# A change to a kernel

A Trainium2 kernel in raw Bass. Each change is traced through the code before it is run; then its result is given, and at the end why.

## The inputs

The reference program's inputs, by name, type and shape:

~~~text
L0_attn_hidden_states: float32 [2, 1024, 256]
L0_attn_Wx: float32 [128, 256]
L0_attn_bx: float32 [128]
L0_attn_Wz: float32 [512, 256]
L0_attn_bz: float32 [512]
L0_attn_conv_w: float32 [512, 1, 4]
L0_attn_conv_b: float32 [512]
L0_attn_WB: float32 [128, 256]
L0_attn_WC: float32 [512, 256]
L0_attn_Wdt_down: float32 [128, 256]
L0_attn_Wdt: float32 [512, 128]
L0_attn_bdt: float32 [512]
L0_attn_A_log: float32 [512, 16]
L0_attn_D: float32 [512]
L0_attn_Wout: float32 [256, 512]
L0_attn_bout: float32 [256]
L0_ffn_gate_kernel: float32 [256, 8]
L0_ffn_w0_kernel: float32 [8, 256, 512]
L0_ffn_w1_kernel: float32 [8, 256, 512]
L0_ffn_wo_kernel: float32 [8, 512, 256]
L0_c: float32 [2, 256]
L0_wmod: float32 [256, 1536]
~~~

## The kernel

This version passes the check below. Parts that the changes do not touch are left out, as marked.

~~~python
import itertools
from contextlib import ExitStack
import numpy as np
import concourse.bass as bass
from concourse import mybir
F32 = mybir.dt.float32
BF16 = mybir.dt.bfloat16
U32 = mybir.dt.uint32
I32 = mybir.dt.int32
ALU = mybir.AluOpType
ACT = mybir.ActivationFunctionType
AX = mybir.AxisListType
P = 128
NB = 2
L = 1024
DM = 256
DIN = 512
DXB = 128
DS = 16
DC = 4
NE = 8
MLP = 512
T = NB * L
NT = T // P
NTB = L // P
KD = DM // P
CH = DIN // P
HF = 512
BLK = P // DS
NG = NB * CH
GS = NG * DS
HC = P // DS
HB = P // (DIN // DXB) // DS
PARTS = 3
KM = MLP // P
LAG = 4
RC = 4
HR = 4
PR = 2
SHARED = (2, 6, 10, 14)
OWN = DS - len(SHARED)
NS = (2 * T - NE) // P + NE
EPS = 1e-5
XW = DM + 5
BX, CB, BDT, DD, BZ, CW, AL = 0, CH, 2 * CH, 3 * CH, 4 * CH, 5 * CH, 5 * CH + CH * DC
NCOL = AL + DIN // BLK
CI8, CIS, CYW, CTRI = P, P + NE, P + NE + NS, P + NE + NS + 2 * P - BLK
SPAIRS = (NS - 3) // 2
RT = T + P
XR = NE * RT + 8 * P
NQ = 4
TQ = NT // NQ
NX = NS - NE
assert NS % 2 and NS - T * 2 // P <= 8
def adaln_mamba_moe(nc, x, cols, rows, consts, sels, cT, wmod, wx, wz, wB, wC, wdd, wdt, wout, gate, w0, w1, wo, out):
    ctx = ExitStack()
    with ctx:
        def sb(name, shape, dt=F32):
            return ctx.enter_context(nc.sbuf_tensor(name, shape, dt))
        def sem(name):
            return ctx.enter_context(nc.semaphore(name))
        xs_dram = nc.dram_tensor("expert_in_scratch", (XR, XW), F32, kind="Internal").ap()
        rows_dram = nc.dram_tensor("mod_rows_scratch", (NB, 4 * DM), F32, kind="Internal").ap()
        B_dram = nc.dram_tensor("B_parts_scratch", (NG, PARTS, 32, L), BF16, kind="Internal").ap()
        A_dram = nc.dram_tensor("A_scratch", (DIN, DS), F32, kind="Internal").ap()
        C_dram = nc.dram_tensor("C_scratch", (NB * DIN, L), F32, kind="Internal").ap()
        du_dram = nc.dram_tensor("du_scratch", (NG, P, L), F32, kind="Internal").ap()
        PS = ctx.enter_context(nc.psum_tensor("PS", [P, 8, HF], F32))
        x_tok = sb("x_tok", [P, NT, DM])
        hT = sb("hT", [P, KD, T])
        uT = sb("uT", [P, NB * CH, L])
# ... lines 72 to 106 left out
        Y = sb("Y", [P, NB * CH * L])
        POOL = 2 * NE * KD * MLP + NT * XW
        pool = sb("pool", [P, POOL])
        def carve(area, size):
            at = [0]
            def take(n, dt=F32):
                words = n if dt is not BF16 else n // 2
                a = area[:, at[0]:at[0] + words]
                at[0] += words
                assert at[0] <= size, at[0]
                return a if dt is F32 else a.bitcast(dt)
            return take
# ... lines 119 to 150 left out
        szT = Y[:, :].rearrange("p (g n) -> p g n", n=L)
# ... lines 152 to 214 left out
        B_hi, B_rest, B_mid, B_lo = (sem(n) for n in ("B_hi", "B_rest", "B_mid", "B_lo"))
        B_out, C_out = sem("B_out"), [sem("C_out0"), sem("C_out1")]
        c_over, passed = sem("c_over"), sem("passed")
        sel_done, stk_free = sem("sel_done"), sem("stk_free")
        stk_in, crep_in = [sem("stk_in0"), sem("stk_in1")], [sem(f"crep_in{h}") for h in range(RC)]
        brep_mm, exp_done, dbu_done, ud_done = sem("brep_mm"), sem("exp_done"), sem("dbu_done"), sem("ud_done")
        spread_in, shared_done = sem("spread_in"), sem("shared_done")
        scan_done, prod_done, ysum_done, yev_done = sem("scan_done"), sem("prod_done"), sem("ysum_done"), sem("yev_done")
        d_done, zero_rows, xs_zeroed, z_mm, sz_done = (sem(n) for n in ("d_done", "zero_rows", "xs_zeroed", "z_mm", "sz_done"))
        folded, gated, bout_done = (sem(n) for n in ("folded", "gated", "bout_done"))
        regated = sem("regated")
        o_mm, x2_step, stat2_done, aggr2_done, rstd2_done, centred = (
            sem(n) for n in ("o_mm", "x2_step", "stat2_done", "aggr2_done", "rstd2_done", "centred"))
        h2_rows, h2_mm, h2_done, g_mm = (sem(n) for n in ("h2_rows", "h2_mm", "h2_done", "g_mm"))
        route_step, gap_done, ex_done, max_done, index_done, picked, rank_mm, rank_read, count_mm = (
            sem(n) for n in ("route_step", "gap_done", "ex_done", "max_done", "index_done", "picked", "rank_mm", "rank_read", "count_mm"))
        w01_in, wo_in, sent, xg_in = sem("w01_in"), sem("wo_in"), [sem(f"sent{q}") for q in range(NQ)], [sem("xg_in0"), sem("xg_in1")]
        xT_mm, xT_done, h0_mm, h01_mm, sil_done, inter_done = (sem(n) for n in ("xT_mm", "xT_done", "h0_mm", "h01_mm", "sil_done", "inter_done"))
        iT_mm, iT_done, oe_mm, yo_done = (sem(n) for n in ("iT_mm", "iT_done", "oe_mm", "yo_done"))
# ... lines 234 to 238 left out
        def o_bank(t):
            return (4, 5)[t] if t < 2 else (t - 2) % 4
        def by_place(rows):
            return rows.rearrange("(h b) n -> b h n", h=HC)
        def owned_to(k):
            return k - shared_to(k)
        def shared_to(k):
            return sum(j < k for j in SHARED)
        def pair(bank):
            return PS[:, bank:bank + 2, :].rearrange("p a n -> p (a n)")
        x_dram = x.rearrange("(t p) n -> p t n", p=P)
# ... lines 250 to 252 left out
        def _(sp):
            wmod_rows = wmod.rearrange("(k p) n -> p k n", p=P)
            def x_rows(q):
                sp.dma_start(x_tok[:, 4 * q:4 * q + 4, :], x_dram[:, 4 * q:4 * q + 4, :]).then_inc(x_in[q], 16)
# ... lines 257 to 285 left out
            sp.dma_start(grow[:, :, :, :].rearrange("p b i n -> p (b i n)"),
                         rows_dram.rearrange("b n -> (b n)").unsqueeze(0).broadcast_to([P, NB * 4 * DM])).then_inc(grow_in, 16)
            def C_to_dram(b, c):
                sp.wait_ge(C_copied, b * CH + c + 2)
                sp.dma_start(C_dram[b * DIN + c * P:b * DIN + c * P + P, :], C_st[:, c % 2, :]).then_inc(C_out[c % 2], 16)
            def taps_of(c):
                for k in range(DC):
                    sp.dma_start(taps[P // DC * k:P // DC * (k + 1), c % 2, :],
                                 x_pad[P // CH * c:P // CH * (c + 1), k:k + L]).then_inc(taps_in[c % 2], 16)
            def du_to_dram(g):
                sp.wait_ge(du_made, g + 1)
                sp.dma_start(du_dram[g], du_st[g % 2]).then_inc(du_out[g % 2], 16)
# ... lines 298 to 313 left out
            def B_of(g2, r):
                sp.dma_start(stk[0:PARTS * 32, r, :],
                             B_dram[bass.ds(g2 * 2 + r, 1)].rearrange("g a i n -> (g a i) n")).then_inc(stk_in[r], 16)
            def du_of(g2, r):
                sp.dma_start(du[:, r, :], du_dram[bass.ds(g2 * 2 + r, 1)].rearrange("g p n -> (g p) n")).then_inc(du_in[r], 16)
            sp.wait_ge(z_mm, 1)
            sp.wait_ge(B_out, 16 * CH * (1 + NB))
# ... lines 321 to 329 left out
            def emptied(n):
                first = n * RT if n < NE else NE * RT + (n - NE) * P
                sp.dma_start(xs_dram[first:first + P, :], zrow[:, :]).then_inc(xs_zeroed, 16)
            sp.sem_inc(prod_done, RC)
            def w0_of(e):
                sp.wait_ge(exp_done, DS * (e + 1))
                sp.dma_start(w0_sb[:, e], w0[e].rearrange("(k p) n -> p k n", p=P)).then_inc(w01_in, 16)
            def C_of(g2, last):
                for r in range(2):
                    for k in range(DS):
# ... lines 340 to 342 left out
                        sp.dma_start(crep[k % RC],
                                     C_dram.rearrange("(h s) n -> h s n", s=DS)[bass.ds((g2 * 2 + r) * HC, HC), k, :]
                                     .unsqueeze(0).broadcast_to([DS, HC, L])).then_inc(crep_in[k % RC], 16)
                        if last and k % 2:
                            emptied(r * NE + k // 2)
# ... lines 348 to 357 left out
            sp.wait_ge(z_mm, CH)
            with sp.Fori(0, NG // 2 - 1) as g2:
                C_of(g2, False)
            C_of(NG // 2 - 1, True)
            sp.wait_ge(ysum_done, RC + NG * DS)
            w0_of(NG - 2)
            w0_of(NG - 1)
            for e in range(NE):
                sp.dma_start(w1_sb[:, e], w1[e].rearrange("(k p) n -> p k n", p=P)).then_inc(w01_in, 16)
            sp.wait_ge(gated, NG)
            for e in range(NE):
                sp.dma_start(wo_sb[:, e], wo[e].rearrange("(k p) n -> p k n", p=P)).then_inc(wo_in, 16)
            for q in range(NQ):
                tiles = slice(TQ * q, TQ * q + TQ)
                sp.wait_ge(x2_step, TQ * q + TQ)
                sp.dma_start(out_dram[:, tiles, :], x_tok[:, tiles, :]).then_inc(x2_out, 16)
            def rows_in(first, r):
                sp.dma_start(xg[:, r, :], xs_dram[bass.ds(first, P), :]).then_inc(xg_in[r], 16)
            sp.wait_ge(o_mm, NT)
            sp.wait_ge(ready_known, 1)
# ... lines 378 to 390 left out
            def row_of(slot):
                return sp.value_load(rtab[0:1, bass.ds(slot, 1)], min_val=0, max_val=XR - P)
# ... lines 393 to 403 left out
        def _(pe):
# ... lines 405 to 442 left out
                def project(bank, k_chunks, w, rhs, done):
                    for half in range(2):
                        for k in range(k_chunks):
                            m = pe.matmul(PS[:, bank + half, :], w(k), rhs(k, half), start=k == 0, stop=k == k_chunks - 1)
                    m.then_inc(done, 1)
                def h_cols(k, half):
                    return hT[:, k, bass.ds(b * L + half * HF, HF)]
                def x_of():
                    pe.wait_ge(h_done, NB * 4)
                    pe.wait_ge(u_done, b * CH + 2)
                    project(2, KD, lambda k: wx_sb[:, k, :], h_cols, x_mm)
                def conv(c):
                    pe.wait_ge(taps_in[c % 2], b * (64 * CH // 2) + (16 + 64 * (c // 2 + 1)))
                    pe.wait_ge(u_done, b * CH + (c + 1))
                    if c == 1:
                        pe.wait_ge(xpad_done, b + 1)
                    project(2 * (c % 2), 1, lambda k: w_conv[:, c, :],
                            lambda k, half: taps[:, c % 2, HF * half:HF * half + HF], conv_mm)
                def dd_of():
                    pe.wait_ge(dt_free, b * CH + 1)
                    project(4, KD, lambda k: wdd_sb[:, k, :], h_cols, six_mm)
                def B_of():
                    pe.wait_ge(C_copied, b * CH + 1)
                    project(6, KD, lambda k: wB_sb[:, k, :], h_cols, six_mm)
                def dt_of(c):
                    pe.wait_ge(dt_free, b * CH + (c + 1))
                    if c == 0:
                        pe.wait_ge(placed_w, 1)
                    project(4, 1, lambda k: wdt_sb[:, P * c:P * c + P],
                            lambda k, half: dtd[:, HF * half:HF * half + HF], dt_mm)
                def C_of(c):
                    if c == 0:
                        pe.wait_ge(wC_in, 16)
                        pe.wait_ge(six_copied, b * 2 + 2)
                    else:
                        pe.wait_ge(C_copied, b * CH + (c + 1))
                    project(6, KD, lambda k: wC_sb[:, k, P * c:P * c + P], h_cols, C_mm)
# ... lines 480 to 499 left out
            def z_of(n, bank):
                b, c = n // CH, n % CH
                pe.wait_ge(sz_done, n + 1)
                project(bank, KD, lambda k: wz_sb[:, k, P * c:P * c + P],
                        lambda k, half: hT[:, k, b * L + half * HF:b * L + half * HF + HF], z_mm)
# ... lines 505 to 526 left out
            def back(g2, r, k):
                if k == 0:
                    pe.wait_ge(yev_done, g2 * 2 + (r + 1))
                    pe.wait_ge(ud_done, g2 * 2 + (r + 1))
                    for half in range(2):
                        pe.matmul(PS[:, 6 + half, :], ident[:, :],
                                  uT[:, bass.ds(g2 * 2 + r, 1), HF * half:HF * half + HF].rearrange("p c n -> p (c n)"),
                                  start=True, stop=False)
                pe.wait_ge(prod_done, g2 * (2 * DS) + (r * DS + k + 1 + RC))
                for half in range(2):
                    m = pe.matmul(PS[:, 6 + half, :], ident[:, :], prod[:, k % PR, HF * half:HF * half + HF],
                                  start=False, stop=k == DS - 1)
                m.then_inc(ysum_done, 1)
            def outward_y(t):
                b, at = t // NTB, t % NTB * P
                if t == 0:
                    pe.wait_ge(folded, 2)
                    pe.wait_ge(gated, CH)
                    pe.wait_ge(dbu_done, 1 + NG * OWN)
                    pe.wait_ge(spread_in, NG * len(SHARED))
                if t in (2, 4):
                    pe.wait_ge(scan_done, 2 + NG * DS - (t == 2))
                if t == NTB:
                    pe.wait_ge(gated, CH * NB)
                if t >= 6:
                    pe.wait_ge(x2_step, t - 3)
                for k in range(CH):
                    m = pe.matmul(PS[:, o_bank(t), 0:DM], uT[:, b * CH + k, at:at + P], (wout0, wout_sb)[b][:, k, :],
                                  start=k == 0, stop=k == CH - 1)
                m.then_inc(o_mm, 1)
            def blocks_of(g2, last):
                for r in range(2):
                    for k in range(DS):
# ... lines 560 to 581 left out
            def turn_h2(t):
                pe.wait_ge(h2_rows, t + 1)
                if t >= 2:
                    pe.wait_ge(h2_done, t - 1)
                for k in range(KD):
                    m = pe.transpose(PS[:, 4 + t % 2, P * k:P * k + P], h2row[:, t, P * k:P * k + P], ident[:, :])
                m.then_inc(h2_mm, 1)
            def logits(t):
                q, i = t // TQ, t % TQ
                pe.wait_ge(h2_done, t + 1)
                if q >= 2 and i == 0:
                    pe.wait_ge(rank_read, q - 1)
                for k in range(KD):
                    m = pe.matmul(PS[:, 6 + q % 2, NE * i:NE * i + NE], h2s[:, t % 2, k, :], gate_sb[:, k, :],
                                  start=k == 0, stop=k == KD - 1)
                m.then_inc(g_mm, 1)
            def ranks(q):
                pe.wait_ge(picked, q + 1)
                for i in range(TQ + (q in (NQ // 2 - 1, NQ - 1))):
                    to = PS[:, 6 + q % 2, P + NE * i:P + NE * i + NE]
                    parts = [(ones, ohs[:, TQ * q + j, :]) for j in range(i)]
                    if q:
                        parts.append((ones, sums[:, q, :]))
                    if i < TQ:
                        parts.append((tri, ohs[:, TQ * q + i, :]))
                    for n, (w, rhs) in enumerate(parts):
                        m = pe.matmul(to, w, rhs, start=n == 0, stop=n == len(parts) - 1)
                m.then_inc(rank_mm, 1)
            def scored(q):
                first = TQ * q
                turn_h2(first)
                for t in range(first + 1, first + TQ):
                    turn_h2(t)
                    logits(t - 1)
                logits(first + TQ - 1)
# ... lines 617 to 630 left out
            def turn(s2, r):
                pe.wait_ge(xg_in[r], s2 * 16 + 16)
                pe.wait_ge(xT_done, s2 * 2 + (r + 1))
                for k in range(KD):
                    m = pe.transpose(PS[:, 0, P * k:P * k + P], xg[:, r, P * k:P * k + P], ident[:, :])
                m.then_inc(xT_mm, 1)
            def expert_of(s2, r):
                return pe.value_load(etab[0:1, bass.ds(s2 * 2 + r, 1)], min_val=0, max_val=NE - 1)
            def hidden(s2, r, e=None):
                if e is None:
                    e = expert_of(s2, r)
                pe.wait_ge(xT_done, s2 * 2 + (r + 2))
                pe.wait_ge(inter_done, s2 * 2 + (r + 1))
                for bank, w, ready in ((2 + 2 * r, w0_sb, h0_mm), (3 + 2 * r, w1_sb, h01_mm)):
                    for k in range(KD):
                        m = pe.matmul(PS[:, bank, :], xgT[:, r, k, :],
                                      w[:, bass.ds(e, 1), k, :].rearrange("p e n -> p (e n)"), start=k == 0, stop=k == KD - 1)
                    m.then_inc(ready, 1)
            def turn_inter(s2, r):
                pe.wait_ge(inter_done, s2 * 2 + (r + 3))
                pe.wait_ge(iT_done, s2 * 2 + (r + 1))
                for k in range(KM):
                    m = pe.transpose(PS[:, 1, P * k:P * k + P], inter[:, r, P * k:P * k + P], ident[:, :])
                m.then_inc(iT_mm, 1)
            def outward(s2, r):
                e = expert_of(s2, r)
                pe.wait_ge(iT_done, s2 * 2 + (r + 2))
                pe.wait_ge(yo_done, s2 * 2 + (r + 1))
                for k in range(KM):
                    m = pe.matmul(PS[:, 6 + r, 0:DM], intT[:, r, k, :],
                                  wo_sb[:, bass.ds(e, 1), k, :].rearrange("p e n -> p (e n)"), start=k == 0, stop=k == KM - 1)
                m.then_inc(oe_mm, 1)
# ... lines 663 to 689 left out
        def _(act):
# ... lines 691 to 703 left out
            for c in range(CH):
                act.dma_start(bx_rows[HB * DS * c:HB * DS * c + HB * DS, :],
                              cols[:, BX + c:BX + c + 1].rearrange("(h i s) n -> h i s n", h=HB, s=DS)[:, 0],
                              allow_slow_non_contiguous=True).then_inc(bx_in, 16)
            act.wait_ge(w_conv_mm, 1)
            act.activation(w_conv, PS[:, 2, :].rearrange("p (c m) -> p c m", c=CH), ACT.Copy).then_inc(w_conv_done, 1)
            act.wait_ge(mod_step, 2)
            def decay_rates():
                act.wait_ge(acol_in, 16 * CH)
                for n in range(NB):
                    act.activation(negA[:, n, :], acol[:, :, :].rearrange("p c s -> p (c s)"), ACT.Exp).then_inc(col_done, 1)
            def place_columns(dst, src):
                act.activation(dst.rearrange("p (t b h) -> p t b h", b=DS, h=HC),
                               src.rearrange("p (t h b) -> p t b h", b=DS, h=HC), ACT.Copy).then_inc(placed_w, 1)
            for b in range(NB):
                if b:
# ... lines 720 to 731 left out
            with act.Fori(0, NB) as b:
                def padded():
                    act.wait_ge(x_mm, b + 1)
                    for r in range(2):
                        act.wait_ge(taps_in[r], b * (64 * CH // 2) + 16)
                    act.activation(x_pad[:, DC - 1:DC - 1 + L], pair(2), ACT.Identity, bias=bx_rows[:, :]).then_inc(xpad_done, 1)
                def silu_u(c):
                    act.wait_ge(conv_mm, b * CH + (c + 3))
                    act.activation(uT[:, bass.ds(b * CH + c, 1), :], pair(2 * (c % 2)).unsqueeze(1), ACT.Silu,
                                   bias=col[:, CB + c:CB + c + 1]).then_inc(u_done, 1)
                def softplus_in(c):
                    act.wait_ge(dt_mm, b * CH + (c + 1))
                    act.wait_ge(sp_min, b * CH + (c + 1))
                    act.activation(spa[:, c % 2, :], pair(4), ACT.Abs, bias=bdt2[:, c:c + 1]).then_inc(sp_abs, 1)
                    act.activation(delta[:, bass.ds(b * CH + c, 1), :], pair(4).unsqueeze(1),
                                   ACT.Relu, bias=bdt2[:, c:c + 1]).then_inc(dt_free, 1)
                    act.wait_ge(sp_abs, b * CH + (c + 1))
                    act.activation(spa[:, c % 2, :], spa[:, c % 2, :], ACT.Exp, scale=-1.0).then_inc(sp_exp, 1)
                def ln_w(c):
                    act.wait_ge(sp_w, b * CH + (c + 1))
                    act.activation(spl[:, c % 2, :], spw[:, c % 2, :], ACT.Ln).then_inc(sp_ln, 1)
                act.wait_ge(six_mm, b * 2 + 1)
                act.activation(dtd, pair(4), ACT.Copy).then_inc(six_copied, 1)
                padded()
                softplus_in(0)
                act.wait_ge(six_copied, b * 2 + 2)
                act.activation(B_parts[:, 0, :], B_st, ACT.Copy).then_inc(B_hi, 1)
                softplus_in(1)
                act.wait_ge(B_rest, b + 1)
                act.activation(B_parts[:, 1, :], B_st, ACT.Copy).then_inc(B_mid, 1)
                ln_w(0)
                ln_w(1)
# ... lines 764 to 773 left out
            def spread_rows():
                act.wait_ge(sels_in, 16)
                for j in range(HB):
                    act.activation(sel[0:PARTS * 32].rearrange("p s (b j q) -> p j s b q", j=HB, b=DS)[:, j],
                                   state_rows[0:PARTS * 32, DS * j:DS * j + DS].unsqueeze(2).unsqueeze(3)
                                   .broadcast_to([PARTS * 32, DS, DS, HC // HB]), ACT.Copy).then_inc(sel_done, 1)
            for n in range(NG - 2):
                act.wait_ge(z_mm, n + 1)
                act.activation(szT[:, n, :], pair(2 * (n % 2)), ACT.Silu, bias=col[:, BZ + n % CH:BZ + n % CH + 1]).then_inc(sz_done, 1)
                if n == 1:
                    spread_rows()
# ... lines 785 to 791 left out
            def decays(g2, r, k):
                n = r * DS + k
                act.wait_ge(scan_done, g2 * (2 * DS) + (n + 1))
                act.activation(pair(2 * (k % 2)).unsqueeze(1),
                               delta[:, bass.ds(g2 * 2 + r, 1), :], ACT.Exp,
                               scale=decay[:, bass.ds(g2 * (2 * DS) + n, 1)]).then_inc(exp_done, 1)
            def spread_B(g2, r, k):
                act.wait_ge(brep_mm, g2 * (2 * DS) + (r * DS + k + 1))
                act.activation(spread[:, :], pair(4), ACT.Copy).then_inc(spread_in, 1)
            def leave(g2, r):
                act.wait_ge(ysum_done, g2 * (2 * DS) + ((r + 1) * DS + RC))
                act.sem_inc(passed, 1)
                act.activation(uT[:, bass.ds(g2 * 2 + r, 1), :], pair(6).unsqueeze(1),
                               ACT.Copy).then_inc(yev_done, 1)
            def skip(g2, r):
                chunk = uT[:, bass.ds(g2 * 2 + r, 1), :]
                act.activation(chunk, chunk, ACT.Copy, scale=Dcol[:, bass.ds(g2 * 2 + r, 1)]).then_inc(ud_done, 1)
            def keep_z(n):
                act.wait_ge(z_mm, n + 1)
                if n == NG - 1:
                    act.wait_ge(du_out[1], 16 * (NG // 2))
                act.activation(szT[:, n, :], pair(6), ACT.Identity, bias=col[:, BZ + n % CH:BZ + n % CH + 1]).then_inc(sz_done, 1)
            def late_silu():
                act.wait_ge(sz_done, 2 + NG)
                act.activation(szT[:, NG - 2:NG, :], szT[:, NG - 2:NG, :], ACT.Silu).then_inc(sz_done, 1)
            def decays_of(g2, first):
                for r in range(2):
                    for k in range(DS):
                        decays(g2, r, k)
                        if first and r == 0 and k == 0:
                            keep_z(NG - 2)
                        if first and r == 0 and k == LAG - 1:
                            keep_z(NG - 1)
                        if first and r == 1 and k == DS // 2:
                            late_silu()
                        if k == 1:
                            skip(g2, r)
                        if k + 1 in SHARED:
                            spread_B(g2, r, k + 1)
                        if k == LAG - 1 and not (first and r == 0):
                            leave(g2 - (1 - r), 1 - r)
            decays_of(0, True)
            with act.Fori(1, NG // 2) as g2:
                decays_of(g2, False)
            leave(NG // 2 - 1, 1)
            def take_h2(t):
                act.wait_ge(h2_mm, t + 1)
                if t >= 2:
                    act.wait_ge(g_mm, t - 1)
                act.activation(h2s[:, t % 2], PS[:, 4 + t % 2, 0:DM].rearrange("p (k n) -> p k n", k=KD), ACT.Copy).then_inc(h2_done, 1)
            def gap_exp(q):
                tiles = slice(TQ * q, TQ * q + TQ)
                act.wait_ge(gap_done, q + 1)
                act.activation(w12[:, 1, tiles], w12[:, 0, tiles], ACT.Exp).then_inc(ex_done, 1)
# ... lines 846 to 849 left out
            def take_rows(s2, r):
                act.wait_ge(xT_mm, s2 * 2 + (r + 1))
                act.wait_ge(h01_mm, s2 * 2 + (r + 1))
                act.activation(xgT[:, r], PS[:, 0, 0:DM].rearrange("p (k n) -> p k n", k=KD),
                               ACT.Copy).then_inc(xT_done, 1)
            def silu_h(s2, r):
                act.wait_ge(h0_mm, s2 * 2 + (r + 1))
                act.wait_ge(inter_done, s2 * 2 + (r + 1))
                act.activation(sil[:, r, :], PS[:, 2 + 2 * r, :], ACT.Silu).then_inc(sil_done, 1)
# ... lines 859 to 862 left out
            def tail(e):
                first = act.value_load(tail_row[0:1, e:e + 1], min_val=0, max_val=XR - P)
                act.dma_start(xs_dram[bass.ds(first, P), :], zrow[:, :]).then_inc(tails_out, 16)
            act.wait_ge(tails_known, 1)
            for s2 in range(2):
# ... lines 868 to 880 left out
        def _(dve):
            dve.wait_ge(ident_by_in, 16)
            dve.tensor_reduce(heads, ident_by.rearrange("p (h i s) -> p h s i", h=HB, s=DS), AX.X, ALU.add).then_inc(heads_done, 1)
            def measured_x(q):
                dve.wait_ge(x_in[q], 16)
                for t in range(4 * q, 4 * q + 4):
                    dve.bn_stats(stat[:, t, :], x_tok[:, t, :]).then_inc(stat_done, 1)
            def gathered_x(b):
                for t in range(NTB * b, NTB * b + NTB):
                    dve.wait_ge(stat_done, t + 1)
                    dve.bn_aggr(mv[:, t, :], stat[:, t, :]).then_inc(aggr_done, 1)
            def normal_x(b):
                dve.wait_ge(rstd_done, b * 2 + 2)
                for j in range(2):
                    if b:
                        dve.wait_ge(turned, (b - 1) * 2 + (j + 1))
                    for t in range(4):
                        at = b * NTB + (4 * j + t)
                        dve.tensor_scalar(xn[:, j, t, :], x_tok[:, at, :], mv[:, at, 0:1],
                                          rstd[:, at:at + 1], ALU.subtract, ALU.mult).then_inc(xn_done, 1)
# ... lines 901 to 903 left out
            dve.tensor_tensor(conv_by.rearrange("p c (k r) -> p (c k) r", k=DC),
                              heads.rearrange("p h s -> p (h s)").unsqueeze(1).broadcast_to([P, CH * DC, HB * DS]),
                              col[:, CW:CW + CH * DC].unsqueeze(2).broadcast_to([P, CH * DC, HB * DS]), ALU.mult).then_inc(conv_by_done, 1)
            measured_x(1)
            gathered_x(0)
# ... lines 909 to 948 left out
            with dve.Fori(0, NB) as b:
                def one_plus(c):
                    dve.wait_ge(sp_exp, b * CH + (c + 1))
                    dve.tensor_scalar(spw[:, c % 2, :], spa[:, c % 2, :], 1.0, None, ALU.add).then_inc(sp_w, 1)
                def rounding(c):
                    dve.wait_ge(sp_ln, b * CH + (c + 1))
                    dve.scalar_tensor_tensor(spw[:, c % 2, :], spw[:, c % 2, :], -1.0, spa[:, c % 2, :],
                                             ALU.add, ALU.subtract).then_inc(sp_k, 1)
                def delta_of(c):
                    dve.wait_ge(sp_k, b * CH + (c + 1))
                    dve.tensor_tensor(spl[:, c % 2, :], spl[:, c % 2, :], spw[:, c % 2, :], ALU.subtract).then_inc(sp_sub, 1)
                    dve.wait_ge(sp_sub, b * CH + (c + 1))
                    dve.tensor_tensor(spl[:, c % 2, :], spl[:, c % 2, :], spa[:, c % 2, :], ALU.min).then_inc(sp_min, 1)
                    dve.wait_ge(sp_min, b * CH + (c + 3))
                    dve.wait_ge(dt_free, b * CH + (c + 2))
                    chunk = delta[:, bass.ds(b * CH + c, 1), :]
                    dve.tensor_tensor(chunk, spl[:, c % 2:c % 2 + 1, :], chunk, ALU.add).then_inc(delta_done, 1)
                def copy_C(c):
                    dve.wait_ge(C_mm, b * CH + (c + 1))
                    dve.wait_ge(C_out[c % 2], b * 32 + 16 * (c // 2 + 1))
                    dve.tensor_copy(C_st[:, c % 2, :], pair(6)).then_inc(C_copied, 1)
                one_plus(0)
                dve.wait_ge(six_mm, b * 2 + 2)
                dve.wait_ge(B_out, (b + 1) * (16 * CH))
                dve.tensor_copy(B_st, pair(6)).then_inc(six_copied, 1)
                dve.wait_ge(B_hi, b + 1)
                dve.tensor_tensor(B_st, B_st, B_parts[:, 0, :], ALU.subtract).then_inc(B_rest, 1)
# ... lines 976 to 994 left out
            ga = [grow[:, b, 0, :].unsqueeze(1) for b in range(NB)]
            dve.tensor_tensor(wout0[:, :, :], wout_sb[:, :, :], ga[0].broadcast_to([P, CH, DM]), ALU.mult).then_inc(folded, 1)
            dve.wait_ge(folded, 1)
            dve.tensor_tensor(wout_sb[:, :, :], wout_sb[:, :, :], ga[1].broadcast_to([P, CH, DM]), ALU.mult).then_inc(folded, 1)
            dve.wait_ge(folded, 2)
            for b in range(NB):
                mine = x_tok[:, NTB * b:NTB * b + NTB, :]
                dve.tensor_tensor(grow[:, b, 0, :], grow[:, b, 0, :], row, ALU.mult).then_inc(bout_done, 1)
                dve.wait_ge(bout_done, 2 * b + 1)
                dve.tensor_tensor(mine, mine, ga[b].broadcast_to([P, NTB, DM]), ALU.add).then_inc(bout_done, 1)
            def drive(g2, r, k):
                n = r * DS + k
                if k == 0:
                    dve.wait_ge(du_in[r], g2 * 16 + 16)
                dve.wait_ge(brep_mm, g2 * (2 * DS) + (n + 1))
                dve.wait_ge(scan_done, g2 * (2 * DS) + n)
                dve.tensor_tensor(dbu_of[owned_to(k) % 3], pair(4), du[:, r, :], ALU.mult).then_inc(dbu_done, 1)
            def scan(g2, r, k):
                n = r * DS + k
                dve.wait_ge(exp_done, g2 * (2 * DS) + (n + 1))
                if k in SHARED:
                    driven = spread[:, :]
                    dve.wait_ge(shared_done, g2 * (2 * len(SHARED)) + (r * len(SHARED) + shared_to(k) + 1))
                else:
                    driven = dbu_of[owned_to(k) % 3]
                    dve.wait_ge(dbu_done, g2 * (2 * OWN) + (r * OWN + owned_to(k) + 2))
                dve.wait_ge(prod_done, g2 * (2 * DS) + (n + RC - HR + 1))
                dve.tensor_tensor_scan(hst[:, k % HR, :], pair(2 * (k % 2)), driven, 0.0,
                                       ALU.mult, ALU.add).then_inc(scan_done, 1)
            def driven_of(g2, last):
                for r in range(2):
                    for k in range(1, DS):
                        if k not in SHARED:
                            drive(g2, r, k)
                        scan(g2, r, k - 1)
                    if r == 0 or not last:
                        drive(g2 + r, 1 - r, 0)
                    scan(g2, r, DS - 1)
            drive(0, 0, 0)
            with dve.Fori(0, NG // 2 - 1) as g2:
                driven_of(g2, False)
            driven_of(NG // 2 - 1, True)
            route = [0]
            def step(ins):
                ins.then_inc(route_step, 1)
                route[0] += 1
            def settled():
                dve.wait_ge(route_step, route[0])
            def route_tables():
                dve.wait_ge(prod_done, RC + NG * DS)
                step(dve.tensor_copy(tri, tri_f[:, :]))
                step(dve.memset(ones, 1.0))
                step(dve.memset(onef, 1.0))
                step(dve.tensor_scalar(e_rows, iota8[:, :], float(RT), None, ALU.mult))
                step(dve.tensor_copy(ef[:, 0:NE], iota8[:, :]))
                step(dve.tensor_copy(etab[:, 0:NE], iota8[:, :]))
            def added_y(t):
                dve.wait_ge(o_mm, t + 1)
                dve.tensor_tensor(x_tok[:, t, :], PS[:, o_bank(t), 0:DM], x_tok[:, t, :], ALU.add).then_inc(x2_step, 1)
            def measured(t):
                dve.wait_ge(x2_step, t + 1)
                dve.bn_stats(stat[:, t, :], x_tok[:, t, :]).then_inc(stat2_done, 1)
            def gathered(t):
                dve.wait_ge(stat2_done, t + 1)
                dve.bn_aggr(mv[:, t, :], stat[:, t, :]).then_inc(aggr2_done, 1)
            def centre(t):
                if t >= TQ:
                    dve.wait_ge(h2_rows, t - TQ + 1)
                dve.wait_ge(aggr2_done, t + 1)
                dve.scalar_tensor_tensor(x2n[:, t % TQ, :], x_tok[:, t, :], mv[:, t, 0:1], grow[:, t // NTB, 2, :],
                                         ALU.subtract, ALU.mult).then_inc(centred, 1)
            def h2_of(t):
                dve.wait_ge(centred, t + 1)
                dve.wait_ge(rstd2_done, 2 * (t // TQ) + 2)
                dve.scalar_tensor_tensor(h2row[:, t, 0:DM], x2n[:, t % TQ, :], rstd[:, t:t + 1], grow[:, t // NTB, 3, :],
                                         ALU.mult, ALU.add).then_inc(h2_rows, 1)
# ... lines 1071 to 1097 left out
            def weights(q):
                tiles = slice(TQ * q, TQ * q + TQ)
                dve.wait_ge(ex_done, q + 1)
                step(dve.tensor_scalar(w12[:, 2, tiles], w12[:, 1, tiles], 1.0, None, ALU.add))
                step(dve.tensor_copy(h2row[:, tiles, DM + 2], idx2[:, q, 0, :]))
                settled()
                step(dve.reciprocal(w12[:, 2, tiles], w12[:, 2, tiles]))
                settled()
                step(dve.tensor_tensor(h2row[:, tiles, DM + 4], w12[:, 1, tiles], w12[:, 2, tiles], ALU.mult))
                settled()
                step(dve.tensor_tensor(h2row[:, tiles, DM + 3], w12[:, 2, tiles], h2row[:, tiles, DM + 4], ALU.subtract))
# ... lines 1109 to 1118 left out
                settled()
                step(dve.tensor_copy(posu[:, :, tiles], posf[:, q]))
                settled()
                dve.sem_inc(placed, 1)
                if q == NQ // 2 - 1:
                    step(dve.tensor_scalar(late, PS[:, 6 + q % 2, P + TQ * NE:P + TQ * NE + NE], float(P), 1.0,
                                           ALU.is_lt, ALU.add))
                    settled()
                    dve.tensor_copy(ready[:, :], late).then_inc(ready_known, 1)
            def gate_y(c):
                dve.wait_ge(yev_done, 1 + c + 1)
                dve.tensor_tensor(uT[:, c, :], uT[:, c, :], szT[:, c, :], ALU.mult).then_inc(gated, 1)
            def residual(q):
                first = TQ * q
                added_y(first)
                for t in range(first + 1, first + TQ):
                    added_y(t)
                    measured(t - 1)
                measured(first + TQ - 1)
                for t in range(first, first + TQ):
                    gathered(t)
            def normal_h2(q):
                for t in range(TQ * q, TQ * q + TQ):
                    centre(t)
                if q == 0:
                    dve.wait_ge(ysum_done, RC + NG * DS)
                for t in range(TQ * q, TQ * q + TQ):
                    h2_of(t)
            residual(0)
            route_tables()
            normal_h2(0)
            gate_y(NG - 1)
            for t in (TQ, TQ + 1):
                added_y(t)
            for t in (TQ, TQ + 1):
                measured(t)
            pick(0)
            weights(0)
            place_of(0)
            added_y(TQ + 2)
            added_y(TQ + 3)
# ... lines 1160 to 1199 left out
            def gate_h(s2, r):
                dve.wait_ge(sil_done, s2 * 2 + (r + 1))
                dve.wait_ge(h01_mm, s2 * 2 + (r + 3))
                dve.wait_ge(iT_mm, s2 * 2 + (r + 1))
                dve.tensor_tensor(inter[:, r, :], sil[:, r, :], PS[:, 3 + 2 * r, :], ALU.mult).then_inc(inter_done, 1)
            def take_inter(s2, r):
                dve.wait_ge(iT_mm, s2 * 2 + (r + 3))
                dve.wait_ge(oe_mm, s2 * 2 + (r + 1))
                dve.tensor_copy(intT[:, r].rearrange("p k n -> p (k n)"), PS[:, 1, :]).then_inc(iT_done, 1)
            def noted_of(s2, r):
                slot = bass.ds(s2 * 2 + r, 1)
                dve.wait_ge(xg_in[r], s2 * 16 + 16)
                dve.tensor_scalar(wsel[:, slot], xg[:, r, DM + 2:DM + 3], ef[:, slot], xg[:, r, DM + 3:DM + 4],
                                  ALU.is_equal, ALU.mult).then_inc(meta_done, 1)
                dve.tensor_copy(btab[:, slot], xg[:, r, DM + 1:DM + 2]).then_inc(meta_done, 1)
                dve.tensor_scalar(ptab[:, slot], xg[:, r, DM:DM + 1], -1.0, float(T), ALU.mult, ALU.add).then_inc(meta_done, 1)
                dve.wait_ge(meta_done, s2 * 8 + (4 * r + 1))
                dve.tensor_tensor(wtab[:, slot], wsel[:, slot], xg[:, r, DM + 4:DM + 5], ALU.add).then_inc(meta_done, 1)
            def leave(s2, r):
                slot = bass.ds(s2 * 2 + r, 1)
                dve.wait_ge(meta_done, s2 * 8 + 4 * (r + 1))
                dve.wait_ge(yo_done, s2 * 2 + (r + 1))
                dve.scalar_tensor_tensor(gsel[:, r, :], grow[:, 1, 1, :], btab[:, slot], grow[:, 0, 1, :],
                                         ALU.mult, ALU.add).then_inc(gsel_done, 1)
                dve.wait_ge(gsel_done, s2 * 2 + (r + 1))
                dve.wait_ge(oe_mm, s2 * 2 + (r + 3))
                dve.wait_ge(yo_free, s2 * 2 + (r + 1))
                dve.scalar_tensor_tensor(yo[:, r, :], PS[:, 6 + r, 0:DM], wtab[:, slot], gsel[:, r, :],
                                         ALU.mult, ALU.mult).then_inc(yo_done, 1)
# ... lines 1229 to 1252 left out
        def _(gp):
# ... lines 1254 to 1261 left out
            for g in range(NG):
# ... lines 1263 to 1266 left out
                if g >= 2:
                    gp.wait_ge(du_out[g % 2], 16 * (g // 2))
                gp.tensor_tensor(du_st[g % 2], delta[:, g, :], uT[:, g, :], ALU.mult).then_inc(du_made, 1)
            def weigh(g2, r, k):
                n = r * DS + k
                gp.wait_ge(scan_done, g2 * (2 * DS) + (n + 3))
                gp.wait_ge(crep_in[k % RC], g2 * (2 * DS // RC * 16) + (n // RC + 1) * 16)
                gp.wait_ge(ysum_done, g2 * (2 * DS) + (n + RC - PR + 1))
                gp.tensor_tensor(prod[:, k % PR, :], hst[:, k % HR, :], crep[k % RC], ALU.mult).then_inc(prod_done, 1)
            def gate_y(g2, r):
                chunk = bass.ds(g2 * 2 + r, 1)
                gp.wait_ge(yev_done, g2 * 2 + (r + 2))
                gp.sem_inc(passed, 1)
                gp.tensor_tensor(uT[:, chunk, :], uT[:, chunk, :], szT[:, chunk, :], ALU.mult).then_inc(gated, 1)
            def weighed_of(g2, first):
                for r in range(2):
                    for k in range(DS):
                        if k + 2 in SHARED:
                            share(g2, r, k + 2)
                        weigh(g2, r, k)
                        if k == RC + 2 and not (first and r == 0):
                            gate_y(g2 - (1 - r), 1 - r)
            def share(g2, r, k):
                gp.wait_ge(du_in[r], g2 * 16 + 16)
                gp.wait_ge(spread_in, g2 * (2 * len(SHARED)) + (r * len(SHARED) + shared_to(k) + 1))
                gp.tensor_tensor(spread[:, :], spread[:, :], du[:, r, :], ALU.mult).then_inc(shared_done, 1)
            gp.sem_inc(ysum_done, RC)
            weighed_of(0, True)
            with gp.Fori(1, NG // 2) as g2:
                weighed_of(g2, False)
            def rstd_of(q):
                tiles = slice(TQ * q, TQ * q + TQ)
                gp.wait_ge(aggr2_done, TQ * q + TQ)
                gp.tensor_scalar(rstd[:, tiles], mv[:, tiles, 1], EPS, None, ALU.add).then_inc(rstd2_done, 1)
                gp.wait_ge(rstd2_done, 2 * q + 1)
                gp.tensor_tensor(rstd[:, tiles], rstd[:, tiles], nhalf[:, tiles], ALU.pow).then_inc(rstd2_done, 1)
            def send(q, part):
                for t, i in list(itertools.product(range(TQ * q, TQ * q + TQ), range(2)))[part]:
                    gp.indirect_dma_start(out=xs_dram, out_offset=bass.IndirectOffsetOnAxis(ap=posu[:, i, t:t + 1], axis=0),
                                          in_=h2row[:, t, :], in_offset=None).then_inc(sent[q], 16)
            rstd_of(0)
            gp.wait_ge(ysum_done, RC + NG * DS)
            gp.memset(h2row[:, 0:NTB, DM + 1], 0.0)
            gp.memset(h2row[:, NTB:NT, DM + 1], 1.0).then_inc(noted, 1)
# ... lines 1311 to 1340 left out
def kernel(**inputs):
# ... lines 1342 to 1347 left out
    def by_channel(v):
        v = v.reshape(CH, P, -1)
        return v.transpose(1, 0, 2).reshape(P, -1)
    def repeated(v):
        v = v.reshape(DXB // DS, 1, DS, -1)
        return _np.broadcast_to(v, (DXB // DS, DIN // DXB, DS, v.shape[-1])).reshape(DIN, -1)
# ... lines 1354 to 1376 left out
    for name, v in arrays.items():
        v = _np.ascontiguousarray(v)
        feeds[f"in_{name}"] = v
        args.append(nc.dram_tensor(f"in_{name}", v.shape, _mybir.dt.from_np(v.dtype), kind="ExternalInput").ap())
    args.append(nc.dram_tensor("out", (T, DM), _mybir.dt.float32, kind="ExternalOutput").ap())
# ... lines 1382 to 1385 left out
~~~

## The check

Each version is built for the chip and then run in the instruction-level simulator with its race detector on. The run must end, and the outputs must be finite and agree with the reference within bounds. A version can fail by a data race, a semaphore race, a deadlock, NaN or inf, wrong values, a read of memory that it has not written, or a refusal by the build. The simulator fills memory that was never written with NaN and refuses most reads of bytes that still belong to an earlier tile.

## Change 1, to the kernel above

~~~diff
--- before.py
+++ after.py
@@ -221,7 +221,7 @@
         spread_in, shared_done = sem("spread_in"), sem("shared_done")
         scan_done, prod_done, ysum_done, yev_done = sem("scan_done"), sem("prod_done"), sem("ysum_done"), sem("yev_done")
         d_done, zero_rows, xs_zeroed, z_mm, sz_done = (sem(n) for n in ("d_done", "zero_rows", "xs_zeroed", "z_mm", "sz_done"))
-        folded, gated, bout_done = (sem(n) for n in ("folded", "gated", "bout_done"))
+        folded, bout_done = (sem(n) for n in ("folded", "bout_done"))
         regated = sem("regated")
         o_mm, x2_step, stat2_done, aggr2_done, rstd2_done, centred = (
             sem(n) for n in ("o_mm", "x2_step", "stat2_done", "aggr2_done", "rstd2_done", "centred"))
@@ -364,7 +364,7 @@
             w0_of(NG - 1)
             for e in range(NE):
                 sp.dma_start(w1_sb[:, e], w1[e].rearrange("(k p) n -> p k n", p=P)).then_inc(w01_in, 16)
-            sp.wait_ge(gated, NG)
+            sp.wait_ge(yev_done, 1 + NG)
             for e in range(NE):
                 sp.dma_start(wo_sb[:, e], wo[e].rearrange("(k p) n -> p k n", p=P)).then_inc(wo_in, 16)
             for q in range(NQ):
@@ -541,13 +541,13 @@
                 b, at = t // NTB, t % NTB * P
                 if t == 0:
                     pe.wait_ge(folded, 2)
-                    pe.wait_ge(gated, CH)
+                    pe.wait_ge(yev_done, 1 + CH)
                     pe.wait_ge(dbu_done, 1 + NG * OWN)
                     pe.wait_ge(spread_in, NG * len(SHARED))
                 if t in (2, 4):
                     pe.wait_ge(scan_done, 2 + NG * DS - (t == 2))
                 if t == NTB:
-                    pe.wait_ge(gated, CH * NB)
+                    pe.wait_ge(yev_done, 1 + CH * NB)
                 if t >= 6:
                     pe.wait_ge(x2_step, t - 3)
                 for k in range(CH):
@@ -798,11 +798,6 @@
             def spread_B(g2, r, k):
                 act.wait_ge(brep_mm, g2 * (2 * DS) + (r * DS + k + 1))
                 act.activation(spread[:, :], pair(4), ACT.Copy).then_inc(spread_in, 1)
-            def leave(g2, r):
-                act.wait_ge(ysum_done, g2 * (2 * DS) + ((r + 1) * DS + RC))
-                act.sem_inc(passed, 1)
-                act.activation(uT[:, bass.ds(g2 * 2 + r, 1), :], pair(6).unsqueeze(1),
-                               ACT.Copy).then_inc(yev_done, 1)
             def skip(g2, r):
                 chunk = uT[:, bass.ds(g2 * 2 + r, 1), :]
                 act.activation(chunk, chunk, ACT.Copy, scale=Dcol[:, bass.ds(g2 * 2 + r, 1)]).then_inc(ud_done, 1)
@@ -828,12 +823,9 @@
                             skip(g2, r)
                         if k + 1 in SHARED:
                             spread_B(g2, r, k + 1)
-                        if k == LAG - 1 and not (first and r == 0):
-                            leave(g2 - (1 - r), 1 - r)
             decays_of(0, True)
             with act.Fori(1, NG // 2) as g2:
                 decays_of(g2, False)
-            leave(NG // 2 - 1, 1)
             def take_h2(t):
                 act.wait_ge(h2_mm, t + 1)
                 if t >= 2:
@@ -1021,19 +1013,26 @@
                 dve.wait_ge(prod_done, g2 * (2 * DS) + (n + RC - HR + 1))
                 dve.tensor_tensor_scan(hst[:, k % HR, :], pair(2 * (k % 2)), driven, 0.0,
                                        ALU.mult, ALU.add).then_inc(scan_done, 1)
-            def driven_of(g2, last):
+            def leave(g2, r):
+                chunk = bass.ds(g2 * 2 + r, 1)
+                dve.wait_ge(ysum_done, g2 * (2 * DS) + ((r + 1) * DS + RC))
+                dve.tensor_tensor(uT[:, chunk, :], pair(6).unsqueeze(1), szT[:, chunk, :], ALU.mult).then_inc(yev_done, 1)
+            def driven_of(g2, first, last):
                 for r in range(2):
                     for k in range(1, DS):
                         if k not in SHARED:
                             drive(g2, r, k)
+                        if k == LAG and not (first and r == 0):
+                            leave(g2 - (1 - r), 1 - r)
                         scan(g2, r, k - 1)
                     if r == 0 or not last:
                         drive(g2 + r, 1 - r, 0)
                     scan(g2, r, DS - 1)
             drive(0, 0, 0)
-            with dve.Fori(0, NG // 2 - 1) as g2:
-                driven_of(g2, False)
-            driven_of(NG // 2 - 1, True)
+            driven_of(0, True, False)
+            with dve.Fori(1, NG // 2 - 1) as g2:
+                driven_of(g2, False, False)
+            driven_of(NG // 2 - 1, False, True)
             route = [0]
             def step(ins):
                 ins.then_inc(route_step, 1)
@@ -1125,9 +1124,8 @@
                                            ALU.is_lt, ALU.add))
                     settled()
                     dve.tensor_copy(ready[:, :], late).then_inc(ready_known, 1)
-            def gate_y(c):
-                dve.wait_ge(yev_done, 1 + c + 1)
-                dve.tensor_tensor(uT[:, c, :], uT[:, c, :], szT[:, c, :], ALU.mult).then_inc(gated, 1)
+            def leave_last():
+                leave(NG // 2 - 1, 1)
             def residual(q):
                 first = TQ * q
                 added_y(first)
@@ -1147,7 +1145,7 @@
             residual(0)
             route_tables()
             normal_h2(0)
-            gate_y(NG - 1)
+            leave_last()
             for t in (TQ, TQ + 1):
                 added_y(t)
             for t in (TQ, TQ + 1):
@@ -1273,27 +1271,19 @@
                 gp.wait_ge(crep_in[k % RC], g2 * (2 * DS // RC * 16) + (n // RC + 1) * 16)
                 gp.wait_ge(ysum_done, g2 * (2 * DS) + (n + RC - PR + 1))
                 gp.tensor_tensor(prod[:, k % PR, :], hst[:, k % HR, :], crep[k % RC], ALU.mult).then_inc(prod_done, 1)
-            def gate_y(g2, r):
-                chunk = bass.ds(g2 * 2 + r, 1)
-                gp.wait_ge(yev_done, g2 * 2 + (r + 2))
-                gp.sem_inc(passed, 1)
-                gp.tensor_tensor(uT[:, chunk, :], uT[:, chunk, :], szT[:, chunk, :], ALU.mult).then_inc(gated, 1)
-            def weighed_of(g2, first):
+            def weighed_of(g2):
                 for r in range(2):
                     for k in range(DS):
                         if k + 2 in SHARED:
                             share(g2, r, k + 2)
                         weigh(g2, r, k)
-                        if k == RC + 2 and not (first and r == 0):
-                            gate_y(g2 - (1 - r), 1 - r)
             def share(g2, r, k):
                 gp.wait_ge(du_in[r], g2 * 16 + 16)
                 gp.wait_ge(spread_in, g2 * (2 * len(SHARED)) + (r * len(SHARED) + shared_to(k) + 1))
                 gp.tensor_tensor(spread[:, :], spread[:, :], du[:, r, :], ALU.mult).then_inc(shared_done, 1)
             gp.sem_inc(ysum_done, RC)
-            weighed_of(0, True)
-            with gp.Fori(1, NG // 2) as g2:
-                weighed_of(g2, False)
+            with gp.Fori(0, NG // 2) as g2:
+                weighed_of(g2)
             def rstd_of(q):
                 tiles = slice(TQ * q, TQ * q + TQ)
                 gp.wait_ge(aggr2_done, TQ * q + TQ)
~~~

### Trace

1. Inventory, in the diff's order.
- Semaphore `gated` is no longer declared.
- SP: the `wo_sb` load waits `yev_done >= 1 + NG`.
- PE `outward_y`: t == 0 waits `yev_done >= 1 + CH`, and t == NTB waits `1 + CH * NB`.
- ACT: `leave` is removed with its three call forms. It held a `ysum_done` wait, a `passed` increment, and the read of banks 6 and 7 into `uT`.
- DVE: a new `leave` multiplies `pair(6)` by `szT[chunk]` into `uT[chunk]` and increments `yev_done`. It is called at `k == LAG`. The first block pair is peeled out of the loop, which becomes `Fori(1, NG // 2 - 1)`.
- DVE: `leave_last()` stands where `gate_y(NG - 1)` stood.
- GpSimd: `gate_y` and its `passed` increment are removed, and the loop is `Fori(0, NG // 2)`.

2. Is `gated` still named anywhere? The printed users were SP, PE, DVE `gate_y` and GpSimd `gate_y`, and all are changed. `passed` stays declared, and no printed line waits on it. Nothing is left dangling in the printed text.

3. Operand legality of `dve.tensor_tensor(uT[:, chunk, :], pair(6).unsqueeze(1), szT[:, chunk, :], ALU.mult)`. The shapes are [128,1,1024] three times. One input is in PSUM and one in SBUF, and the output is fp32 in SBUF. The Trainium skill's PSUM page allows a VectorE instruction one tensor input from PSUM, so this is legal. No new buffer is allocated.

4. Counts of `yev_done`. `back(0,0,0)` waits for 1, so one increment precedes the blocks; its line is left out. Block g = g2*2+r then makes it g+2. PE at t = 0 waits 5, which is blocks 0..3 (batch 0). At t = 8 it waits 9, which is all eight blocks. SP also waits 9. Could DVE's first increment stand in for the initial one? `leave(0,0)` waits `ysum_done >= 20`, and PE reaches that only after `back(0,0,0)` has passed its wait for 1. The increments are ordered.

5. DVE loop trips. `driven_of(0, True, False)` calls `leave(0,0)` at r=1, k=4 only. Trips g2 = 1 and 2 call `leave(g2-1,1)` at r=0 and `leave(g2,0)` at r=1. The last, g2 = 3, calls `leave(2,1)` and `leave(3,0)`. That is seven blocks, 0..6, and `leave_last` is `leave(3,1)`, block 7. The wait values: `leave(0,0)` 20, `leave(0,1)` 36, `leave(3,1)` 3*32+32+4 = 132 = RC + NG*DS. Each block leaves once.

6. Can the in-loop `leave` deadlock? At r=1, k=4 of g2=0, DVE has issued `drive(0,1,4)` and scans through n = 18. For `ysum_done` 20 the product n = 15 is needed.
- `weigh` waits `scan_done >= 18`. With the two initial counts implied by `2 + NG * DS`, that is scan 15, which is done.
- It also waits `ysum_done >= 18`, which is back 13.
- `share(0,1,2)` follows weigh 15 on GpSimd, and scan 18 already needed it, so product 15 is issued before DVE arrives.

PE then needs back 15. The next block's `back(...,0)` waits for this leave, while `drive(0,1,4)` needs `brep_mm` of front 4. This closes only if front 4 precedes that back. `blocks_of` is partly left out, and no printed line shows otherwise. No cycle is established.

7. Is `szT` ready for DVE? Chunks 0..5 are written by ACT before its decays. The late Silu of chunks 6 and 7 comes at r=1, k=8 of the first pair. DVE's scans wait on `exp_done` from later ACT instructions: `leave(3,0)` follows scan n = 18 of g2 = 3, which waits `exp_done >= 115`. ScalarE's queue is strict FIFO, and those exps come after the Silu. Covered.

8. `uT[chunk]` hazards. ACT `skip` writes it and increments `ud_done`. PE's identity matmul waits on that, and DVE waits for the block's last `ysum_done`, so the write in `leave` follows both. `outward_y` reads `uT` after the `yev_done` values of step 4. SP's `wo_sb` load after 9 also follows the last `szT` read, now made by DVE.

9. Banks 6 and 7 between blocks: `back` at k == 0 waits `yev_done >= g2*2+r+1`, the previous block's leave, before `start=True`. That closes for blocks 1..7.

10. Banks 6 and 7 after block 7. The next writer is `logits(t)` of q = 0, at `PS[:, 6 + q % 2, ...]`, bank 6. Its waits are `h2_done >= t + 1` and, only for q >= 2, `rank_read`. What used to order it behind the last read of `pair(6)`? ACT's `leave(NG // 2 - 1, 1)` stood ahead of `take_h2` on ACT's queue, and `h2_done` comes from `take_h2`. The removed block carried that order.

11. Now follow the new order. DVE runs `residual(0)`, `route_tables()`, `normal_h2(0)`, then `leave_last()`. In `normal_h2(0)`, `h2_of(0)` and `h2_of(1)` bring `h2_rows` to 1 and 2. PE `scored(0)` is `turn_h2(0)`, `turn_h2(1)`, `logits(0)`. The turns wait only `h2_rows` 1 and 2 and write banks 4 and 5. ACT `take_h2(0)` waits `h2_mm >= 1` and gives `h2_done` 1. `logits(0)` may then write bank 6, columns 0..7, with start=True. DVE still has `h2_of(2)`, `h2_of(3)` and the 1024-column read of banks 6 and 7 ahead of it. None of these waits names `yev_done` 9.

12. Could another PE wait close it? Only `outward_y(8)` waits `yev_done >= 9`. The PE lines that interleave `outward_y` with `scored` are left out. `outward_y(8)` also waits `x2_step >= 5`, which is `added_y(4)`, after `leave_last`; `outward_y(10)` waits for 7, which follows `pick(0)` and so needs the scores. Placing t = 8 ahead of `scored(0)` is therefore possible but not shown. The printed waits of `scored` give no order. The DVE wait for `ysum_done` 132 in `normal_h2` orders only PE's earlier matmuls, not the later read.

13. The consequence. A PE write and a VectorE read of one bank and quadrant are unordered. The PSUM page calls this a collision, and overwritten columns would also corrupt block 7's `uT`.

14. GpSimd remainder: `weighed_of(g2)` over 0..3 keeps `weigh` and `share` and their values. `rstd_of(0)` waits on `aggr2_done` only. Nothing new there.

15. Weighing. Counts, operands and in-loop ordering hold. The fault met first is expected to be the unordered pair on bank 6: `logits(0)` against `leave_last`, since the ACT ordering went away and the read now comes after the `h2_rows` increments that release `logits`. Wrong values would be only its consequence. The remaining doubt is the unseen PE order of `outward_y(8)`. The forecast is a data race.

Verdict before the run: it fails with a data race (chance of passing: 27 in 100).

### Result

The version failed with a data race.

~~~text
PsumBankConflict: PSUM bank conflict (core 0): PE WRITE(PS) and the earlier DVE READ(PS) both use PSUM bank 6, partitions 0-31, and nothing orders them: the earlier instruction is DVE instruction #388 and engine PE is only synchronized with DVE instructions through #385.
Prior Instruction I-4278 : DVE TensorTensor wait:S[ysum_done]>=132 out=[dt.float32@uT_set+7168:[[8192, 128], [1, 1024]]] in=[dt.float32@PS_set+3072:[[4096, 128], [1, 1024]], dt.float32@Y_set+7168:[[8192, 128], [1, 1024]]] op=AluOpType.mult  update:S[yev_done]++1
Current Instruction I-1681 :  PE Matmult wait:S[h2_done]>=1 out=[dt.float32@PS_set+3072:[[4096, 128], [1, 8]]] in=[dt.float32@gate_sb_set:[[16, 128], [1, 8]], dt.float32@hT_set+1024:[[4096, 128], [1, 128]]] start_tensor_calc=True stop_tensor_calc=False tile_size=(128, 128) tile_position=(0, 0) 
~~~

## Trying a fix

Steps 10 and 11 found it. Instruction I-1681 is `logits(0)`, held only by `h2_done >= 1`; DVE #388 is `leave_last`, reading bank 6 after `ysum_done >= 132`. PE is synchronized only through DVE #385. `logits(0)` needs `yev_done >= 9`.

~~~diff
--- before.py
+++ after.py
@@ -590,4 +590,6 @@
                 q, i = t // TQ, t % TQ
                 pe.wait_ge(h2_done, t + 1)
+                if t == 0:
+                    pe.wait_ge(yev_done, 1 + NG)
                 if q >= 2 and i == 0:
                     pe.wait_ge(rank_read, q - 1)
~~~

Count 9 arrives only from block 7's DVE read, so `logits(0)` and every later PE write to banks 6 and 7 follow it. `leave_last` precedes `pick(0)` on DVE, and `normal_h2(0)` needs no score, so the wait closes no cycle. The counts stay unchanged. The risk is a later ordering that ACT's old `leave` or the GpSimd gate supplied to left-out lines; the printed lines show none. Chance of passing: 85 in 100.

The patched version passed the check.

The pass confirms that the wait for `yev_done` 9 orders `logits(0)` behind the DVE read and closes no cycle; the patched version was not run on a chip. It cures the fault. Later PE writes to banks 6 and 7 follow on PE's queue, so no second place needs mending. It keeps the whole change. The overlap of `logits(0)` with the last leave that it removes was the fault itself, and the kernel before the change did not allow it either.

## Why change 1 failed

The deciding rule comes from the Trainium skill's PSUM page: a TensorE write and a VectorE read of one bank and quadrant must be ordered. Before the change, the last read of `pair(6)` stood ahead of `take_h2` on ACT's queue, so `h2_done >= 1` also stood behind that read.

A chip could be harmed: by the PSUM page, if the two accesses overlap in time, that raises `PSUM_COLLISION`, and colliding readers mostly get wrong data.

The trace in hindsight. Steps 10 and 11 decided it, and both hold.

False details:
- Step 1, "its three call forms": ACT had two calls, `leave(g2 - (1 - r), 1 - r)` and `leave(NG // 2 - 1, 1)`.
- Step 14, "`rstd_of(0)` waits on `aggr2_done` only": it also waits `rstd2_done`, for 1. Neither touches the fault.

Steps 4, 6 and 12 rested partly on left-out lines: the initial `yev_done` increment in step 4, and PE's order of issue in steps 6 and 12. The message settles step 12: no `outward_y(8)` wait ordered PE behind the read. The patched version's pass shows that step 6's possible cycle does not occur, and it is consistent with the initial count of 1. Step 13's wrong values were named as a consequence, not a second fault.

When the last read of a PSUM bank moves to another engine, find the next writer of that bank and check that it is ordered behind the moved read, by its own waits or by earlier waits on its queue; the old order may have come only from the queue of the engine that used to read.
